# A change to a kernel

A Trainium2 kernel in raw Bass. Each change is traced through the code before it is run; then its result is given, and at the end why.

## The inputs

From the reference program:

~~~python
kernel_name = 'mk_conv_preact_d4_conv_nchw1024_r2_3c9fa2'
~~~

The reference program's inputs, by name, type and shape:

~~~text
x: float32 [8, 512, 32, 32]
L0_conv_conv_w: float32 [512, 537]
L0_conv_conv_b: float32 [512]
L1_conv_in_proj_w: float32 [1536, 512]
L1_conv_in_proj_b: float32 [1536]
L1_conv_dw_w: float32 [512, 1, 3]
L1_conv_dw_b: float32 [512]
L1_conv_dbc_w: float32 [34, 512]
L1_conv_dbc_b: float32 [34]
L1_conv_A_log: float32 [2, 8]
L1_conv_Dparam: float32 [2]
L1_conv_mobius: float32 [2, 4]
L1_conv_out_proj_w: float32 [512, 512]
L1_conv_out_proj_b: float32 [512]
L2_conv_weight: float32 [512, 512]
L2_conv_bias: float32 [512, 1]
L3_conv_weight: float32 [512, 512]
L3_conv_bias: float32 [512, 1]
~~~

## The kernel

This version passes the check below. Parts that the changes do not touch are left out, as marked.

~~~python
from contextlib import ExitStack
import numpy as np
import concourse.bass as bass
from concourse import mybir
F32, F16, I32 = mybir.dt.float32, mybir.dt.float16, mybir.dt.int32
ALU, ACT, AX = mybir.AluOpType, mybir.ActivationFunctionType, mybir.AxisListType
P = 128
B, C, H, W = 8, 512, 32, 32
N = H * W
KC = C // P
HALF = 512
NT = N // P
S, HEADS = 8, 2
DH = C // HEADS
J = 1 + 2 * S
ROW = DH + J
# ... lines 17 to 26 left out
def constants():
    v = np.arange(P)
    parts = {}
    parts["ident"] = np.eye(P)
    parts["upto"] = v[:, None] <= v[None, :]
    parts["after"] = v[:, None] > v[None, :]
    same8 = (v[:, None] // T8) == (v[None, :] // T8)
    parts["same8"] = same8
    parts["after8"] = same8 & (v[:, None] > v[None, :])
    parts["group_mean"] = ((v[:, None] // 16) == (v[None, :] // 16)) / 16.0
    parts["ones"] = np.ones((P, P))
    blocks = [(s, size) for size in (128, 64, 32, 16) for s in range(0, P, size)]
    left, right = np.zeros((P, HEADS, G)), np.zeros((P, HEADS, G))
    keep = np.ones((P, HEADS))
    for h in range(HEADS):
        groups = [g for g in range(G) if g != FAR_GROUP[h]]
        for g, (s, size) in zip(groups, blocks):
            left[s:s + size // 2, h, g] = 1
            right[s + size // 2:s + size, h, g] = 1
        left[:, h, FAR_GROUP[h]] = right[:, h, FAR_GROUP[h]] = 1
        keep[FAR_GROUP[h] * S:(FAR_GROUP[h] + 1) * S, h] = 0
    parts["left"], parts["right"] = left, right
    parts["off_left"], parts["off_right"] = BIG * (1 - left), BIG * (1 - right)
    parts["keep"] = keep
    parts["within8"] = (v[:, None] % T8) <= np.arange(T8)[None, :]
    parts["eq8"] = (v[:, None] % T8) == np.arange(T8)[None, :]
    parts["block16"] = (v[:, None] // T8) == np.arange(P // T8)[None, :]
    n = np.arange(N).reshape(NT, P).T
    y, x = n // W, n % W
    inside = np.zeros((P, NT, 5, 5))
    for r in range(5):
        for c in range(5):
            inside[:, :, r, c] = ((y + r - 2 >= 0) & (y + r - 2 < H) & (x + c - 2 >= 0) & (x + c - 2 < W))
    parts["inside"] = inside
# ... lines 61 to 66 stand in the diff
        a = np.asarray(a, np.float32).reshape(P, -1)
        at[name] = (pos, a.shape[1])
        pos += a.shape[1]
        cols.append(a)
    return at, np.concatenate(cols, axis=1)
def build(nc, d):
    at, packed = constants()
    with ExitStack() as ctx:
        def sb(name, shape, dt=F32):
            return ctx.enter_context(nc.sbuf_tensor(name, shape, dt))
        def sem(name):
            return ctx.enter_context(nc.semaphore(name))
        w_hi = {"L0": sb("w0_hi", [P, KC, C], F16), "in": sb("win_hi", [P, KC, 3 * C], F16),
                "L2": sb("w2_hi", [P, KC, C], F16), "L3": sb("w3_hi", [P, KC, C], F16)}
        w_lo = {"L0": sb("w0_lo", [P, KC, C], F16), "in": sb("win_lo", [P, KC, 3 * C], F16),
                "L2": sb("w2_lo", [P, KC, C], F16), "L3": sb("w3_lo", [P, KC, C], F16)}
        w_corr = sb("w_corr", [P, C], F16)
        w_out = sb("w_out", [P, KC, C])
        w_dbc = sb("w_dbc", [P, KC, HEADS * J])
        cst = sb("cst", [P, packed.shape[1]])
        def const(name):
            o, n = at[name]
            return cst[:, o:o + n]
        ident, upto, after, same8, after8 = map(const, ("ident", "upto", "after", "same8", "after8"))
        X = (sb("x_even", [P, KC, N]), sb("x_odd", [P, KC, N]))
        buf_a = sb("buf_a", [P, KC * N])
        buf_b = sb("buf_b", [P, KC * N + 16])
        gate = sb("gate", [P, KC, N])
        res = sb("res", [P, KC, N])
        rows = sb("rows", [P, HEADS * NT * ROW])
        work = sb("work", [P, 2 * N])
        work2 = sb("work2", [P, 7 * DH])
        scan_tmp = sb("scan_tmp", [P, 2 * NT * T8 * S])
        mv = sb("mv", [P, 2, NT, G])
        mv8 = sb("mv8", [P, NT, T8])
        md8 = sb("md8", [P, NT * T8])[:, :]
        gam = sb("gam", [S, HEADS, NT])
        a_col = sb("a_col", [S, HEADS])
        sm = sb("sm", [P, 8, 16])
        bn = [sb(f"bn{g}", [P, KC, 2, 6]) for g in range(4)]
        st = [sb(f"st{g}", [P, KC, 6]) for g in range(4)]
        shift = sb("shift", [P, 2, KC])
        minus_half = sb("minus_half", [P, 1])[:, :]
# ... lines 110 to 115 stand in the diff
        norm_row = sb("norm_row", [NT, P])[:, :]
        zero_pad = sb("zero_pad", [2, REACH])[:, :]
        def pair(t):
            v = t[:, 0:KC * N].bitcast(F16).rearrange("p (a k n) -> p a k n", a=2, k=KC)
            return v[:, 0], v[:, 1]
        a_hi, a_lo = pair(buf_a)
        b_hi, b_lo = pair(buf_b)
        gn_hi_of = (a_hi, a_hi, b_hi, b_hi)
        gn_lo_of = (a_lo, a_lo, b_lo, b_lo)
        conv_in = buf_b[:, 0:KC * (N + 2)].rearrange("p (b n) -> p b n", b=KC)
        conv_out = res[:, 2:4, :]
        yscan = buf_b[:, 0:KC * N].rearrange("p (h c d) -> p h c d", h=HEADS, c=NT)
        rows4 = rows[:, :].rearrange("p (h t r) -> p h t r", h=HEADS, t=NT)
        ytok = [rows[:, h * NT * ROW:h * NT * ROW + NT * DH].rearrange("p (t d) -> p t d", t=NT)
                for h in range(HEADS)]
        gram = rows[:, 0:NT * PITCH].rearrange("p (t w) -> p t w", t=NT)
        near = rows[:, NT * PITCH:NT * (PITCH + 2 * REACH + 1)].rearrange("p (t j) -> p t j", t=NT)
        near_shifts = bass.AP(near.tensor, near.offset, [list(near.ap[0]), [2 * REACH + 1, NT], [W, 5], [1, 5]])
        factors = rows[:, NT * (PITCH + 2 * REACH + 1):NT * (PITCH + 2 * REACH + 1) + 2 * NT * TAPS] \
            .rearrange("p (a t k) -> p a t k", a=2, t=NT)
        corr_tok = work2[:, 3 * HALF:3 * HALF + NT * TAPS].rearrange("p (t k) -> p t k", t=NT)
        arg8 = scan_tmp[:, 0:NT * T8 * S].rearrange("p (a s) -> p a s", s=S)
        mvc = scan_tmp[:, NT * T8 * S:].rearrange("p (c t s) -> p c t s", c=NT, t=T8)
        corr3 = scan_tmp[:, 0:NT * 96].rearrange("p (t a k) -> p t a k", t=NT, a=3)
        def scratch(z):
            v = X[1 - z][:, :, :].rearrange("p k n -> p (k n)")
            return [v[:, a * N:(a + 1) * N] for a in range(4)]
        mmat = work[:, 0:N]
        diag = work[:, N:2 * N]
        normed = work[:, :].rearrange("p (b n) -> p b n", b=2)
        tmp = work2[:, 0:3 * HALF].rearrange("p (b n) -> p b n", b=3)
        diag_room = scan_tmp[:, NT * 96:NT * 96 + 2 * P].rearrange("p (b n) -> p b n", b=2)
        hst = work2[:, :].rearrange("p (c d) -> p c d", c=7)
        bdbc_sb = sb("bdbc_sb", [P, HEADS * J])
        ps = [ctx.enter_context(nc.psum_tensor(f"bank{i}", [P, HALF], F32)) for i in range(8)]
        gn_ps = [ps[7][:, 2 * KC * g:2 * KC * (g + 1)].rearrange("p (k a) -> p k a", k=KC) for g in range(4)]
        norm_ps = ps[7][0:NT, P:2 * P]
        shift_ps = ps[6]
        gram_bank = (1, 2, 5, 6)
        gram_ps = lambda t: ps[gram_bank[t // 2]][:, (t % 2) * WIN:(t % 2 + 1) * WIN]
        tok_banks = ((4, 5), (6, 3))
        yt_bank = ((5, 6), (3, 4), (3, 3), (4, 4))
        dh_bank = lambda c: (5, 6, 0, 5)[c // 2]
        factor_bank = ((3, 5), (5, 3))
        in_bank = (3, 4, 6, 1, 2, 1, 2, 1, 2, 1, 4, 5, 6, 3, 2, 1, 4, 5) + (2, 1) * 3
        out_bank = (0, 1, 2, 5, 6, 0, 3, 4)
        l2_bank = (3, 4, 0, 1, 2, 5, 3, 4)
        l0_bank = (0, 1, 2, 5, 3, 4, 0, 1)
        l3_bank = (2, 5, 3, 4, 0, 1, 2, 5)
# ... lines 165 to 170 stand in the diff
        WI = {"L0": 0, "in": 1, "L2": 2, "L3": 3}
        names = """w_in_L0 w_in_in w_in_L2 w_in_L3 w_hi_L0 w_hi_in w_hi_L2 w_hi_L3 w_lo_L0 w_lo_in w_lo_rest
            w_sc_in w_max w_maxc w_maxt w_maxr w_maxb w_scl w_corrz mob_in par_in rest_in cst_in score_out score_in0 score_in1
            p_abcd p_sqrt p_count p_zero p_score p_rank a_in a_exp x_in x_out early_in
            pad_zero pad_out gram_mm gram_d norm_t norm_max norm_pow norm_row norm_out norm_in norm_m gram_ev gram_pad
            gram_out0 gram_out1 gram_out2 gram_out3 gram_in corr_msk corr_t corr_cp corr_lo
# ... lines 177 to 183 stand in the diff
                   gram_mm=NT, gram_d=NT, norm_t=1, norm_max=2, norm_pow=2, norm_row=1, norm_out=16, norm_in=16, norm_m=2, gram_ev=NT,
                   gram_pad=5, gram_out0=16, gram_out1=16, gram_out2=16, gram_out3=16, gram_in=16 * NT, corr_msk=1, corr_t=2, corr_cp=2, corr_lo=2,
                   l0_done=8, l0_evac=8, l0_add_pool=4, l0_add_dve=4, in_done=24, in_evac=24, out_done=8, out_evac=8, out_add=8,
                   l2_done=8, l2_add=8, l3_done=8, l3_add=8,
                   conv_pad=1, conv_mac=3 * KC, conv_act=KC, tok_mm=KC, tok_ev=KC, dbc_mm=1, sp_z=2,
                   sp_dve=10, sp_act=2, row_ready=1, scattered0=16 * NT, scattered1=16 * NT, scanrows0=16, scanrows1=16,
# ... lines 190 to 196 stand in the diff
                    f"gn_bias{g}": 1, f"gn_hi{g}": KC, f"gn_norm{g}": KC, f"gn_split{g}": KC}
        CMP_STEPS = 3 + 2 * NT - 1 + 1
        SCORES = 5 + 2 * 14
        def wait(eng, name, m, n):
            if n:
                eng.wait_ge(s[name], m * per[name] + n)
        def images(eng, image):
            image(0, 0)
            with eng.Fori(0, (B - 2) // 2) as j:
                image(2 * j + 1, 1)
                image(2 * j + 2, 0)
            image(B - 1, 1, True)
        def l0_added(eng, m, u):
            wait(eng, "l0_add_pool", m, (u + 2) // 2)
            wait(eng, "l0_add_dve", m, (u + 1) // 2)
        def half_of(u):
            o, half = divmod(u, 2)
            return o, slice(half * HALF, (half + 1) * HALF)
        def out_unit_of(u):
            half, o = divmod(u, KC)
            return o, slice(half * HALF, (half + 1) * HALF)
        def in_unit_at(q):
            part, u = divmod(q, 8)
            return (part,) + half_of(u)
        def is_first(m):
# ... lines 222 to 234 left out
        cmp_room = flat(gate)[:, 6 * C:6 * C + N // 2]
        score_col = md8[:, 0:HEADS * NT]
        counts = sm[:, 0:3, :]
        mob = sb("mob", [P, 40])
        rank_sum = sb("rank_sum", [P, HEADS * NT])
        wmax = sb("wmax", [P, 17])
        @block.sync
        def _(eng):
# ... lines 243 to 246 left out
            for k in range(KC):
                eng.dma_start(X[0][:, k, :], d["x"][0, k * P:(k + 1) * P, :]).then_inc(s["x_in"], 16)
# ... lines 249 to 254 left out
            eng.dma_start(bass.AP(d_norm.tensor, d_norm.offset, [[N + REACH, 2], [1, REACH]]), zero_pad).then_inc(s["pad_out"], 16)
# ... lines 256 to 258 left out
            def correlation(m):
                wait(eng, "gram_pad", m, 5)
                def band_in(pair):
                    wait(eng, f"gram_out{pair}", m, 16)
                    for t in (2 * pair, 2 * pair + 1):
                        band = bass.AP(d_gram.tensor, d_gram.offset + t * P * PITCH, [[PITCH + 1, P], [W, 5], [1, 5]])
                        eng.dma_start(corr_tok[:, t, :].rearrange("p (r c) -> p r c", r=5), band).then_inc(s["gram_in"], 16)
                def norms_around():
                    wait(eng, "norm_row", m, 1)
                    eng.dma_start(d_norm[0, REACH:REACH + N].rearrange("(t p) -> t p", t=NT), norm_row).then_inc(s["norm_out"], 16)
                    wait(eng, "norm_out", m, 16)
                    around = bass.AP(d_norm.tensor, d_norm.offset, [[1, P], [P, NT], [1, 2 * REACH + 1]])
                    eng.dma_start(near, around).then_inc(s["norm_in"], 16)
                for pair in range(NT // 2):
                    wait(eng, "gram_ev", m, 2 * pair + 2)
                    eng.dma_start(d_gram[2 * pair:2 * pair + 2].rearrange("t p w -> p t w"),
                                  gram[:, 2 * pair:2 * pair + 2, :]).then_inc(s[f"gram_out{pair}"], 16)
                    if pair:
                        band_in(pair - 1)
                if is_first(m):
                    norms_around()
                    band_in(NT // 2 - 1)
                else:
                    band_in(NT // 2 - 1)
                    norms_around()
            def image(m, z, last=False):
                first = is_first(m)
                def early(k):
                    eng.dma_start(normed[:, k % 2, :], d["x"][bass.ds(m + 1, 1), k * P:(k + 1) * P, :].rearrange("a p n -> (a p) n")).then_inc(s["early_in"], 16)
                if not (first or last):
                    wait(eng, "gn_split1", m, KC)
                    early(0)
                    early(1)
                    wait(eng, "gn_raw0", m + 1, 4)
                    early(2)
                    early(3)
# ... lines 295 to 309 stand in the diff
                    eng.dma_start(d["out"][bass.ds(m, 1), k * P:(k + 1) * P, :].rearrange("a p n -> (a p) n"), X[z][:, k, :]).then_inc(s["x_out"], 16)
            correlation(0)
            eng.wait_ge(s["p_score"], SCORES)
            for h in range(HEADS):
                eng.dma_start(d_score[h], score_col[:, NT * h:NT * h + NT]).then_inc(s["score_out"], 16)
            eng.wait_ge(s["score_out"], 16 * HEADS)
            for h in range(HEADS):
                eng.dma_start(score_rows[h], d_score[h].rearrange("p q -> (p q)").unsqueeze(0).broadcast_to([P, N])).then_inc(s[f"score_in{h}"], 16)
            eng.wait_ge(s["w_lo_L0"], KC + 1)
            weights("L2")
            weights("L3")
            images(eng, image)
            eng.wait_ge(s["x_out"], B * per["x_out"])
        @block.gpsimd
        def _(eng):
            eng.memset(corr_stage, 0.0).then_inc(s["w_corrz"], 1)
            eng.memset(zero_pad, 0.0).then_inc(s["pad_zero"], 1)
            eng.memset(minus_half, -0.5).then_inc(s["half_in"], 1)
            eng.wait_ge(s["half_in"], 1)
            def rstd(m, g):
                wait(eng, f"gn_var{g}", m, 3)
                eng.tensor_tensor(st[g][:, :, 4], st[g][:, :, 3], minus_half.broadcast_to([P, KC]), ALU.pow).then_inc(s[f"gn_rstd{g}"], 1)
            def chunk_rstd(m, g, k):
                wait(eng, f"gn_var{g}", m, 4 * k + 3)
                eng.tensor_tensor(st[g][:, k:k + 1, 4], st[g][:, k:k + 1, 3], minus_half, ALU.pow).then_inc(s[f"gn_rstd{g}"], 1)
            def pads(m):
                eng.memset(gram[:, :, 0:2], 0.0).then_inc(s["gram_pad"], 1)
                eng.memset(gram[:, :, 2 + WIN:PITCH], 0.0).then_inc(s["gram_pad"], 1)
                eng.memset(gram[:, 0, 2:2 + 64], 0.0).then_inc(s["gram_pad"], 1)
                eng.memset(gram[:, NT - 1, 2 + WIN - 64:2 + WIN], 0.0).then_inc(s["gram_pad"], 1)
                eng.memset(corr3[:, :, :, TAPS:], 0.0).then_inc(s["gram_pad"], 1)
            def norms(m):
                for half in range(2):
                    wait(eng, "norm_max", m, half + 1)
                    c = slice(half * NT // 2, (half + 1) * NT // 2)
                    eng.tensor_tensor(square[:, 1, c], square[:, 0, c], minus_half.broadcast_to([P, NT // 2]), ALU.pow).then_inc(s["norm_pow"], 1)
            def l0_add(m, z, u):
                o, c = half_of(u)
                wait(eng, "l0_evac", m, u + 1)
                eng.tensor_tensor(X[z][:, o, c], X[z][:, o, c], tmp[:, u % 3, :], ALU.add).then_inc(s["l0_add_pool"], 1)
# ... lines 350 to 355 stand in the diff
                    eng.wait_ge(s["w_lo_in"], KC)
                else:
                    wait(eng, "l3_done", m - 1, 8)
                eng.nop(nofuse=True)
                eng.memset(conv_in[:, :, 0:N + 2:N + 1], 0.0).then_inc(s["conv_pad"], 1)
                l0_added(eng, m, 7)
                eng.nop(nofuse=True)
                eng.memset(hst, 0.0).then_inc(s["h_zero"], 1)
                wait(eng, "row_ready", m, 1)
                wait(eng, "tok_ev", m, KC)
                eng.nop(nofuse=True)
                for h in range(HEADS):
                    if h and not (first or last):
                        rstd(m + 1, 0)
                    if first:
                        eng.wait_ge(s["p_rank"], h + 1)
                        eng.nop(nofuse=True)
# ... lines 373 to 378 stand in the diff
                    eng.tensor_tensor(diag.rearrange("p (c b t) -> p c b t", c=NT, t=T8),
# ... lines 380 to 396 stand in the diff
                    wait(eng, "yt_mm", m, 2 * KC)
                    eng.nop(nofuse=True)
                    pads(m + 1)
                    rstd(m, 2)
                    norms(m + 1)
                    rstd(m, 3)
                    l0_adds(m + 1, 1 - z)
                    rstd(m + 1, 1)
                else:
                    for g in (2, 3):
                        for k in range(KC):
                            chunk_rstd(m, g, k)
            rstd(0, 0)
            pads(0)
            norms(0)
            def in_low(n):
                k, v = wchunks["in"][n]
                eng.wait_ge(s["w_hi_in"], n + 1)
                eng.tensor_tensor(w_lo["in"][:, k, :], v, w_hi["in"][:, k, :], ALU.subtract).then_inc(s["w_lo_in"], 1)
            in_low(0)
            l0_add(0, 0, 0)
            in_low(1)
            l0_add(0, 0, 2)
            in_low(2)
            l0_add(0, 0, 4)
# ... lines 422 to 426 left out
        def _(eng):
# ... lines 428 to 432 left out
                eng.dma_start(par[:, col:col + n], d[name]).then_inc(s["par_in"], 16)
            eng.dma_start(par[:, TAP:TAP + 3 * KC], d["taps"]).then_inc(s["par_in"], 16)
            eng.dma_start(bdbc_sb[:, :], d["bdbc"].broadcast_to([P, HEADS * J])).then_inc(s["par_in"], 16)
            eng.dma_start(mob[:, 24:40], d["alog"].broadcast_to([P, 16])).then_inc(s["a_in"], 16)
            eng.dma_start(par[:, 56:58], d["dpar"].broadcast_to([P, 2])).then_inc(s["a_in"], 16)
            for h in range(HEADS):
                eng.dma_start(a_col[:, h:h + 1], d["alog_col"][h]).then_inc(s["a_in"], 16)
            eng.wait_ge(s["p_abcd"], 3)
            act(mob[:, 20:22], mob[:, 18:20], ACT.Sqrt).then_inc(s["p_sqrt"], 1)
            scale = lambda name: par[:, SCL + WI[name]:SCL + WI[name] + 1]
            def l0_weights():
                eng.wait_ge(s["w_scl"], 4)
                for k, v in wchunks["L0"]:
                    act(w_hi["L0"][:, k, :], v, ACT.Copy, scale=scale("L0")).then_inc(s["w_hi_L0"], 1)
                for t in range(NT):
                    a, z = (64 if t == 0 else 0), (WIN - 64 if t == NT - 1 else WIN)
                    wait(eng, "gram_mm", 0, (t | 1) + 1)
                    act(gram[:, t, 2 + a:2 + z], gram_ps(t)[:, a:z], ACT.Copy).then_inc(s["gram_ev"], 1)
                for r in range(3):
                    act(w_corr[32 * r:32 * r + 32, :], corr_stage[32 * r:32 * r + 32, :], ACT.Copy, scale=par[32 * r:32 * r + 32, SCL:SCL + 1]).then_inc(s["w_hi_L0"], 1)
            def inv(name):
                return par[:, INV + WI[name]:INV + WI[name] + 1]
            def normalize(m, g, k, x, by_chunk=False):
                if k == 0 or by_chunk:
                    wait(eng, f"gn_bias{g}", m, k + 1 if by_chunk else 1)
# ... lines 458 to 465 stand in the diff
                act(normed[:, k % 2, :], x[:, k, :], ACT.Identity, bias=st[g][:, k, 5:6], scale=st[g][:, k, 4:5]).then_inc(s[f"gn_norm{g}"], 1)
            def in_weights(n):
                eng.wait_ge(s["w_scl"], 8)
                k, v = wchunks["in"][n]
                act(v, v, ACT.Copy, scale=scale("in")).then_inc(s["w_sc_in"], 1)
                eng.wait_ge(s["w_sc_in"], n + 1)
                act(w_hi["in"][:, k, :], v, ACT.Copy).then_inc(s["w_hi_in"], 1)
            def rest_weights():
                eng.wait_ge(s["w_scl"], 12)
                for name in ("L2", "L3"):
                    for k, v in wchunks[name]:
                        act(w_hi[name][:, k, :], v, ACT.Copy, scale=scale(name)).then_inc(s["w_hi_" + name], 1)
            def shifts_copy(m, half):
                wait(eng, "corr_t", m, half + 1)
                act(corr[0:96, half * HALF:(half + 1) * HALF], shift_ps[0:96, :], ACT.Copy).then_inc(s["corr_cp"], 1)
            def l0_evac(m, u):
                o, _ = half_of(u)
                wait(eng, "l0_done", m, u + 1)
                if u >= 3:
                    l0_added(eng, m, u - 3)
                act(tmp[:, u % 3, :], ps[l0_bank[u]][:, :], ACT.Relu, bias=par[:, B0 + o:B0 + o + 1], scale=inv("L0")).then_inc(s["l0_evac"], 1)
            def out_evac(m, u):
                o, _ = out_unit_of(u)
                wait(eng, "out_done", m, u + 1)
# ... lines 490 to 492 left out
            def in_evac(m, q):
# ... lines 494 to 501 left out
                if part == 1:
                    wait(eng, "in_evac", m, q + 1)
                    act(dst, dst, ACT.Silu).then_inc(s["silu2"], 1)
# ... lines 505 to 513 left out
            def image(m, z, last=False):
                first = is_first(m)
# ... lines 516 to 521 left out
                def first_tap(k):
                    if first:
# ... lines 524 to 527 left out
                        act(conv_out[:, k % 2, :], conv_in[:, k, 1:N + 1], ACT.Identity, bias=par[:, BCONV + k:BCONV + k + 1],
# ... lines 529 to 553 left out
                if first:
# ... lines 555 to 568 left out
                def scan_factors(h):
                    for half in range(2):
                        wait(eng, "fac_tp", m, 4 * h + half + 1)
                        act(pT[:, half * HALF:(half + 1) * HALF], ps[factor_bank[h][0] + half][:, :], ACT.Copy,
                            scale=const("keep")[:, h:h + 1]).then_inc(s["fac_ptq"], 1)
# ... lines 574 to 576 left out
                def scan_y(h, j):
                    wait(eng, "y_mm", m, 4 * h + j + 1)
                    act(yscan[:, h, 2 * j:2 * j + 2, :], ps[3 + j % 2][:, :].rearrange("p (c d) -> p c d", c=2),
                        ACT.Copy).then_inc(s["y_ev"], 1)
# ... lines 581 to 598 left out
                if first:
# ... lines 600 to 605 left out
                elif not last:
# ... lines 607 to 625 left out
                if not last:
# ... lines 627 to 664 left out
        def _(eng):
# ... lines 666 to 684 left out
            xs, ys = const("grid")[:, 0:NT], const("grid")[:, NT:2 * NT]
# ... lines 686 to 725 left out
            def scales(first, n, rnd, between=None):
# ... lines 727 to 733 left out
                scl = par[:, SCL + first:SCL + first + n].bitcast(I32)
                invs = par[:, INV + first:INV + first + n].bitcast(I32)
                eng.tensor_copy(par[:, SCL + first:SCL + first + n], ps[7][:, 0:n]).then_inc(s["w_scl"], 1)
# ... lines 737 to 799 left out
            def split(m, g, k, last=False):
                wait(eng, f"gn_hi{g}", m, k + 1)
                wait(eng, f"gn_norm{g}", m, k + 1)
                hi, lo = (a_hi, a_lo) if g == 3 and last else (gn_hi_of[g], gn_lo_of[g])
                TT(lo[:, k, :], normed[:, k % 2, :], hi[:, k, :], ALU.subtract).then_inc(s[f"gn_split{g}"], 1)
            def input_stats(m, z):
                wait(eng, "x_in", m, per["x_in"])
# ... lines 807 to 831 left out
            scales(0, 1, 0, lambda: split(0, 0, 0))
            split(0, 0, 1)
            score_step(0)
            score_step(1)
            split(0, 0, 2)
            score_step(2)
            split(0, 0, 3)
# ... lines 839 to 858 left out
            def small_factors():
# ... lines 860 to 865 left out
                for h in range(HEADS):
                    TS(deq8[:, h, :], const("eq8"), par[:, 56 + h:57 + h], None, ALU.mult)
            cmp_row = cmp_room.bitcast(F16).rearrange("p (n t) -> p n t", t=NT)
            def rank_step(h, t):
# ... lines 870 to 893 left out
                if t == NT - 1:
# ... lines 895 to 899 left out
                    eng.tensor_copy(rank[:, h, :], own).then_inc(s["p_rank"], 1)
# ... lines 901 to 914 left out
            def largest(m, half):
                c = slice(half * NT // 2, (half + 1) * NT // 2)
# ... lines 917 to 921 left out
            def corr_factors(m):
                wait(eng, "norm_in", m, 16)
                TT(factors[:, 0].rearrange("p t (r c) -> p t r c", r=5),
                   near_shifts,
                   const("inside").rearrange("p (t r c) -> p t r c", t=NT, r=5), ALU.mult).then_inc(s["norm_m"], 1)
# ... lines 927 to 933 left out
            def corr_low(m, half):
                wait(eng, "corr_cp", m, half + 1)
                c = slice(half * HALF, (half + 1) * HALF)
# ... lines 937 to 965 left out
            def image(m, z, last=False):
                first = is_first(m)
                for k in range(KC):
                    if first and k == 1:
                        rest_scales()
                    if first:
# ... lines 972 to 978 left out
                    if not first:
                        TS(dst, src[:, 1:N + 1], w[1], par[:, BCONV + k:BCONV + k + 1], ALU.mult, ALU.add).then_inc(s["conv_mac"], 1)
                    wait(eng, "conv_mac", m, 3 * k + 1)
                    STT(dst, src[:, 0:N], w[0], dst, ALU.mult, ALU.add).then_inc(s["conv_mac"], 1)
                    wait(eng, "conv_mac", m, 3 * k + 2)
                    STT(dst, src[:, 2:N + 2], w[2], dst, ALU.mult, ALU.add).then_inc(s["conv_mac"], 1)
                if first:
                    ranks(1)
                if not (first or last):
# ... lines 988 to 1020 left out
                if first:
                    ranks(8)
                if not (first or last):
# ... lines 1024 to 1027 left out
                if first:
# ... lines 1029 to 1034 left out
                if not (first or last):
# ... lines 1036 to 1039 left out
                def gated(n, k, half):
                    wait(eng, "yt_mm", m, n + 1)
                    wait(eng, "silu2", m, 8)
                    wait(eng, "in_evac", m, 16 + 2 * k + 2)
                    c = slice(half * HALF, (half + 1) * HALF)
                    TT(gate[:, k, c], ps[yt_bank[k][half]][:, :], gate[:, k, c], ALU.mult).then_inc(s["y_gate"], 1)
                    wait(eng, "y_gate", m, n + 1)
                    TT(gate[:, k, c], gate[:, k, c], res[:, k, c], ALU.add).then_inc(s["y_res"], 1)
# ... lines 1048 to 1051 left out
                if first:
# ... lines 1053 to 1055 left out
                if first:
                    variance(m + 1, 0)
                elif not last:
                    split(m + 1, 0, 0)
                gated(6, 2, 1)
                gated(7, 3, 1)
                if first:
                    bias(m + 1, 0)
                elif not last:
                    split(m + 1, 0, 1)
                if last:
                    last_layers(m, z)
                    return
                for u in range(8):
                    out_unit(m, z, u)
                    if first and 2 < u < 7:
                        split(m + 1, 0, u - 3)
                    if u == 0 and not first:
                        split(m + 1, 0, 2)
                    if u == 2 and not first:
                        split(m + 1, 0, 3)
# ... lines 1077 to 1092 left out
                for k in range(KC):
                    diagonal_of(m + 1, k)
                    gram_evac(m + 1, 4 + k)
                    split(m, 2, k)
# ... lines 1097 to 1117 left out
                split(m, 3, 0)
                split(m, 3, 1)
                l0_unit(m + 1, 1 - z, 0)
                l0_unit(m + 1, 1 - z, 1)
                split(m, 3, 2)
                l0_unit(m + 1, 1 - z, 2)
                split(m, 3, 3)
# ... lines 1125 to 1133 left out
                for u in range(1, 4):
                    add_unit(m, z, u, 3)
                    split(m + 1, 1, u - 1)
                split(m + 1, 1, 3)
                for u in range(4, 8):
                    add_unit(m, z, u, 3)
            def last_layers(m, z):
                for u in range(8):
                    if u == 7:
                        split(m, 2, 0)
# ... lines 1144 to 1149 left out
                split(m, 2, 1)
                chunk_bias(m, 2, 3)
                split(m, 2, 2)
                split(m, 2, 3)
                for u in range(8):
# ... lines 1155 to 1160 left out
                    if 5 <= u < 7:
                        split(m, 3, u - 5, True)
                chunk_bias(m, 3, 3)
                split(m, 3, 2, True)
                split(m, 3, 3, True)
# ... lines 1166 to 1170 left out
            def scan_masks(m, h):
# ... lines 1172 to 1175 left out
                left = const("left").rearrange("p (h g) -> p h g", h=HEADS)[:, h]
                right = const("right").rearrange("p (h g) -> p h g", h=HEADS)[:, h]
                TT(mv[:, 0], dtg, left.unsqueeze(1).broadcast_to([P, NT, G]), ALU.mult).then_inc(s["fac_mv"], 1)
                TT(mv[:, 1], dtg, right.unsqueeze(1).broadcast_to([P, NT, G]), ALU.mult).then_inc(s["fac_mv"], 1)
                TT(mv8[:, :, :], dt.unsqueeze(2).broadcast_to([P, NT, T8]),
                   const("within8").unsqueeze(1).broadcast_to([P, NT, T8]), ALU.mult).then_inc(s["fac_mv"], 1)
                TT(mvc[:, :, :, :], cst_c.unsqueeze(2).broadcast_to([P, NT, T8, S]),
                   const("eq8").unsqueeze(1).unsqueeze(3).broadcast_to([P, NT, T8, S]), ALU.mult).then_inc(s["fac_mv"], 1)
            def scan_factors(m, h, z):
# ... lines 1185 to 1188 left out
                wait(eng, "dh_mm", m, 4 * h)
# ... lines 1190 to 1202 left out
                for half in range(2):
                    c = slice(4 * half, 4 * half + 4)
# ... lines 1205 to 1215 left out
                TT(m8, m8, const("within8").unsqueeze(1).broadcast_to([P, NT, T8]), ALU.mult).then_inc(s["fac_8"], 1)
                wait(eng, "fac_8", m, 5 * h + 4)
                TT(m8, m8, deq8[:, h, :].unsqueeze(1).broadcast_to([P, NT, T8]), ALU.add).then_inc(s["fac_8"], 1)
            def scan_states(m, h):
                far = FAR_GROUP[h] * S
                hp = slice(far, far + S)
                if h == 0:
                    wait(eng, "h_zero", m, 1)
                else:
                    wait(eng, "y_mm", m, 4 * h)
                for c in range(NT - 1):
                    wait(eng, "dh_mm", m, 4 * h + c // 2 + 1)
# ... lines 1228 to 1236 left out
                for half in range(2):
                    wait(eng, "mm_m", m, 2 * h + half + 1)
                    c = slice(half * HALF, (half + 1) * HALF)
# ... lines 1240 to 1269 left out
            split(0, 1, 0)
            maxima("L3", [v for _, v in wchunks["L3"]][0:2], 13)
            split(0, 1, 1)
            maxima("L3", [v for _, v in wchunks["L3"]][2:4], 15)
            split(0, 1, 2)
            split(0, 1, 3)
            images(eng, image)
        @block.tensor
        def _(eng):
# ... lines 1279 to 1281 left out
            def exchange(rnd, n):
# ... lines 1283 to 1285 left out
                mm(ps[7][:, 0:n], const("ones")[0:n, :], par[0:n, WMAX:WMAX + n], True, True).then_inc(s["w_maxb"], 1)
            def gn_sum(m, g):
                wait(eng, f"gn_stat{g}", m, per[f"gn_stat{g}"])
                mm(gn_ps[g], const("group_mean"), st[g][:, :, 0:2], True, True).then_inc(s[f"gn_sum{g}"], 1)
            def chunk_sum(m, g, k):
# ... lines 1291 to 1293 left out
                mm(gn_ps[g][:, k, :], const("group_mean"), st[g][:, k, 0:2], True, True).then_inc(s[f"gn_sum{g}"], 1)
            def passes(wname, col, g, k, c, bank, start, stop, last=False):
                oc = slice(col * P, (col + 1) * P)
                his, los = (a_hi, a_lo) if g == 3 and last else (gn_hi_of[g], gn_lo_of[g])
# ... lines 1298 to 1301 left out
            def gram_of(m, between=None):
                if is_first(m):
                    for k in range(KC):
                        wait(eng, "gn_split0", m, k + 1)
                        for t in range(NT):
                            a, z = (64 if t == 0 else 0), (WIN - 64 if t == NT - 1 else WIN)
                            tok, win = slice(t * P, (t + 1) * P), slice(t * P - 64 + a, t * P - 64 + z)
# ... lines 1309 to 1314 left out
                for t in range(NT):
                    a, z = (64 if t == 0 else 0), (WIN - 64 if t == NT - 1 else WIN)
                    tok, win = slice(t * P, (t + 1) * P), slice(t * P - 64 + a, t * P - 64 + z)
# ... lines 1318 to 1345 left out
            def layer(m, stage, bank_ready, after_second=None, after_fifth=None, last=False):
                banks = (l2_bank, l3_bank)[stage - 2]
                for k in range(KC):
                    wait(eng, f"gn_split{stage}", m, k + 1)
                    for u in range(4):
# ... lines 1351 to 1353 left out
                        ins = passes(f"L{stage}", o, stage, k, c, banks[u], k == 0, k == KC - 1, last)
                        if k == KC - 1:
                            ins.then_inc(s[f"l{stage}_done"], 1)
                    if last and k == 0:
# ... lines 1358 to 1360 left out
                for u in range(4, 8):
                    o, c = half_of(u)
                    bank_ready(u)
                    for k in range(KC):
                        ins = passes(f"L{stage}", o, stage, k, c, banks[u], k == 0, k == KC - 1, last)
# ... lines 1366 to 1368 left out
                    if last and stage == 2:
                        if 4 <= u < 7:
                            chunk_sum(m, 3, u - 4)
            def image(m, z, last=False):
                first = is_first(m)
                pfac, qfac, pT, qT = scratch(z)
                def in_step(q, k):
                    part, o, c = in_unit_at(q)
                    if k == 0:
                        if q < 5 and q != 2 and not first:
# ... lines 1379 to 1383 left out
                    if q == 0:
                        wait(eng, "gn_split1", m, k + 1)
                        if first:
# ... lines 1387 to 1397 left out
                def tokens(k):
                    wait(eng, "conv_act", m, k + 1)
                    if first and k == 0:
                        eng.wait_ge(s["rest_in"], 32)
                    if k == 0:
                        wait(eng, "in_evac", m, 2)
                        if not first:
# ... lines 1405 to 1420 left out
                if first:
# ... lines 1422 to 1430 left out
                if not (first or last):
                    gn_sum(m + 1, 0)
                filler(4)
                def scan_sums(h):
# ... lines 1435 to 1438 left out
                    offl = const("off_left").rearrange("p (h g) -> p h g", h=HEADS)[:, h].unsqueeze(1).broadcast_to([P, NT, G])
                    offr = const("off_right").rearrange("p (h g) -> p h g", h=HEADS)[:, h].unsqueeze(1).broadcast_to([P, NT, G])
# ... lines 1441 to 1447 left out
                    mm(b7[0:S, 320:328], const("ones")[:, 0:S], r[:, :, DH], True, True).then_inc(s["fac_mm"], 1)
# ... lines 1449 to 1455 left out
                def factor_rows(h, a):
# ... lines 1457 to 1461 left out
                    if h and a == 1:
                        wait(eng, "y_ev", m, 4)
# ... lines 1464 to 1469 left out
                def scan_inner(h):
# ... lines 1471 to 1478 left out
                    for c in range(NT - 1):
# ... lines 1480 to 1485 left out
                        if c % 2 == 1 or c == NT - 2:
                            ins.then_inc(s["dh_mm"], 1)
                def scan_y(h):
                    r = rows4[:, h]
                    for c in range(NT):
                        j = c // 2
                        wait(eng, "m_ev", m, 2 * h + 2)
                        if j >= 2:
                            wait(eng, "y_ev", m, 4 * h + j - 1)
                        out = ps[3 + j % 2][:, (c % 2) * DH:(c % 2 + 1) * DH]
                        ins = mm(out, mmat[:, c * P:(c + 1) * P], r[:, c, 0:DH], True, c == 0)
                        if c > 0:
                            wait(eng, "h_st", m, 7 * h + c)
                            ins = mm(out, qT[:, c * P:(c + 1) * P], hst[:, c - 1, :], False, True)
                        if c % 2 == 1:
                            ins.then_inc(s["y_mm"], 1)
                scan_sums(0)
                piece(6)
                factor_rows(0, 0)
                piece(2)
                factor_rows(0, 1)
                scan_inner(0)
                scan_sums(1)
                filler(1)
                scan_y(0)
                factor_rows(1, 0)
                piece(2)
                factor_rows(1, 1)
                scan_inner(1)
                piece(6)
                scan_y(1)
                def y_chunk(k, half):
                    if k == 0 and half == 0:
# ... lines 1519 to 1525 stand in the diff
                        ins = eng.transpose(ps[yt_bank[k][half]][:, (t % 4) * P:(t % 4 + 1) * P],
                                            ytok[k // 2][:, t, (k % 2) * P:(k % 2 + 1) * P], ident)
                    ins.then_inc(s["yt_mm"], 1)
                def out_part(u, k):
                    o, c = out_unit_of(u)
                    return mm(ps[out_bank[u]][:, :], w_out[:, k, o * P:(o + 1) * P], gate[:, k, c], k == 0, k == KC - 1)
                for k in (0, 1):
                    y_chunk(k, 0)
                    y_chunk(k, 1)
                piece(1)
                wait(eng, "in_evac", m, 23)
                for k in (0, 1):
                    wait(eng, "y_res", m, 2 * k + 1)
                    out_part(0, k)
                    out_part(2, k)
                piece(3)
                out_part(3, 0)
                out_part(3, 1)
                wait(eng, "in_evac", m, 24)
                out_part(1, 0)
                out_part(1, 1)
                y_chunk(2, 0)
                y_chunk(3, 0)
                wait(eng, "y_res", m, 4)
                out_part(4, 0)
                out_part(4, 1)
                if first:
                    gn_sum(m + 1, 0)
                wait(eng, "y_res", m, 5)
                out_part(0, 2)
                out_part(1, 2)
                wait(eng, "y_res", m, 6)
# ... lines 1558 to 1563 left out
                wait(eng, "y_res", m, 7)
                out_part(4, 2)
                wait(eng, "y_res", m, 8)
                out_part(4, 3).then_inc(s["out_done"], 1)
                for u in range(5, 8):
                    if u == 5:
                        wait(eng, "out_evac", m, 1)
                    else:
                        wait(eng, "y_gate", m, u + 1)
# ... lines 1573 to 1575 left out
                    if last:
                        chunk_sum(m, 2, u - 5)
                if not last:
                    wait(eng, "out_evac", m, 5)
                    gram_of(m + 1, lambda: gn_sum(m, 2))
                def l2_bank_ready(u):
                    if u < 3:
                        wait(eng, "out_evac", m, (7, 8, 6)[u])
                    elif u < 6:
                        if not last:
# ... lines 1586 to 1588 left out
                if first:
                    eng.wait_ge(s["w_lo_rest"], 2 * KC)
                layer(m, 2, l2_bank_ready, after_fifth=None if last else lambda: norm_rows(m + 1), last=last)
                if not last:
# ... lines 1593 to 1611 left out
                def l3_bank_ready(u):
                    if last:
# ... lines 1614 to 1618 left out
                layer(m, 3, l3_bank_ready, after_second=None if last else lambda: gn_sum(m + 1, 1), last=last)
# ... lines 1620 to 1650 left out
def kernel(**inputs):
    import concourse.bacc as bacc
    from concourse.bass_utils import run_bass_kernel_spmd as run
    g = {k: np.asarray(v) for k, v in inputs.items()}
# ... lines 1655 to 1658 left out
    arrays = {
        "x": g["x"].reshape(B, C, N),
# ... lines 1661 to 1677 left out
    for name, a in arrays.items():
        feed["in_" + name] = a = np.ascontiguousarray(a)
        d[name] = nc.dram_tensor("in_" + name, a.shape, mybir.dt.from_np(a.dtype), kind="ExternalInput").ap()
    d["out"] = nc.dram_tensor("out_x", (B, C, N), F32, kind="ExternalOutput").ap()
# ... lines 1682 to 1684 left out
~~~

## The check

Each version is built for the chip and then run in the instruction-level simulator with its race detector on. The run must end, and the outputs must be finite and agree with the reference within bounds. A version can fail by a data race, a semaphore race, a deadlock, NaN or inf, wrong values, a read of memory that it has not written, or a refusal by the build. The simulator fills memory that was never written with NaN and refuses most reads of bytes that still belong to an earlier tile.

## Change 1, to the kernel above

~~~diff
--- before.py
+++ after.py
@@ -61,6 +61,7 @@
     step = np.arange(W - 1, dtype=np.float32) / np.float32(W - 1)
     line = np.concatenate([np.float32(-1) * (np.float32(1) - step) + step, [np.float32(1)]]).astype(np.float32)
     parts["grid"] = np.concatenate([line[x], line[y]], axis=1)
+    parts["token"] = np.repeat(n[:, :, None], 2, axis=2).astype(np.int32).view(np.float32)
     at, cols = {}, []
     pos = 0
     for name, a in parts.items():
@@ -110,6 +111,7 @@
         par = sb("par", [P, 64])
         corr = sb("corr", [P, 2 * HALF], F16)
         rank = sb("rank", [P, HEADS, NT], I32)
+        order = sb("order", [P, HEADS, NT, 2], I32)
         deq8 = sb("deq8", [P, HEADS, T8])
         amat = sb("amat", [P, HEADS, S])
         square = sb("square", [P, 2, NT])
@@ -165,6 +167,7 @@
         d_gram = nc.dram_tensor("d_gram", (NT, P, PITCH), F32, kind="Internal").ap()
         d_norm = nc.dram_tensor("d_norm", (1, N + 2 * REACH), F32, kind="Internal").ap()
         d_scan = [nc.dram_tensor(f"d_scan{h}", (N, ROW), F32, kind="Internal").ap() for h in range(HEADS)]
+        d_order = [nc.dram_tensor(f"d_order{h}", (N, 2), I32, kind="Internal").ap() for h in range(HEADS)]
         d_score = [nc.dram_tensor(f"d_score{h}", (P, NT), F32, kind="Internal").ap() for h in range(HEADS)]
         d_y = [nc.dram_tensor(f"d_y{h}", (N, DH), F32, kind="Internal").ap() for h in range(HEADS)]
         B0, BIN, BCONV, BOUT, BL2, BL3, TAP, WMAX, SCL, INV = 0, 4, 16, 20, 24, 28, 32, 44, 48, 52
@@ -177,7 +180,7 @@
             l0_done l0_evac l0_add_pool l0_add_dve in_done in_evac out_done out_evac out_add l2_done l2_add l3_done l3_add
             conv_pad conv_mac conv_act tok_mm tok_ev dbc_mm sp_z sp_dve sp_act row_ready scattered0 scattered1 scanrows0 scanrows1
             fac_mv fac_mm fac_arg fac_exp fac_gam fac_pq fac_8 fac_diag fac_tp fac_ptq mm_m m_ev dh_mm h_zero h_st y_mm y_ev y_out0 y_out1 y_in00 y_in01 y_in10 y_in11
-            yt_mm y_gate y_res silu2 half_in""".split()
+            yt_mm y_gate y_res silu2 half_in order_out order_in""".split()
         gn_names = [f"gn_{what}{g}" for g in range(4) for what in ("raw", "stat", "sum", "var", "rstd", "bias", "hi", "norm", "split")]
         s = {n: sem(n) for n in names + gn_names}
         per = dict(x_in=16 * KC, early_in=16 * KC, x_out=16 * KC,
@@ -190,7 +193,7 @@
                    fac_mv=8, fac_mm=2 * HEADS, fac_arg=3 * HEADS, fac_exp=3 * HEADS, fac_gam=HEADS, fac_pq=3 * HEADS,
                    fac_8=5 * HEADS, fac_diag=HEADS, fac_tp=4 * HEADS, fac_ptq=4 * HEADS, mm_m=2 * HEADS,
                    m_ev=2 * HEADS, dh_mm=4 * HEADS, h_zero=1, h_st=7 * HEADS, y_mm=4 * HEADS, y_ev=4 * HEADS,
-                   y_out0=64, y_out1=64, y_in00=8 * NT, y_in01=8 * NT, y_in10=8 * NT, y_in11=8 * NT, yt_mm=2 * KC, y_gate=2 * KC, y_res=2 * KC, silu2=8)
+                   y_out0=16 * NT, y_out1=16 * NT, y_in00=16, y_in01=16, y_in10=16, y_in11=16, yt_mm=2 * KC, y_gate=2 * KC, y_res=2 * KC, silu2=8)
         for g in range(4):
             offset = 1 if g >= 2 else 0
             per |= {f"gn_raw{g}": 3 * KC, f"gn_stat{g}": 2 + offset, f"gn_sum{g}": 1, f"gn_var{g}": 3 + offset, f"gn_rstd{g}": 1,
@@ -295,15 +298,26 @@
                 for h in range(HEADS):
                     wait(eng, f"scattered{h}", m, 16 * NT)
                     eng.dma_start(rows4[:, h], d_scan[h].rearrange("(c p) r -> p c r", p=P)).then_inc(s[f"scanrows{h}"], 16)
-                for h in range(HEADS):
-                    for j in range(4):
-                        wait(eng, "y_ev", m, 4 * h + j + 1)
-                        eng.dma_start(d_y[h].rearrange("(c p) r -> p c r", p=P)[:, 2 * j:2 * j + 2, :],
-                                      yscan[:, h, 2 * j:2 * j + 2, :]).then_inc(s[f"y_out{h}"], 16)
+                if first:
+                    for h in range(HEADS):
+                        eng.wait_ge(s["order_out"], 16 * NT * (h + 1))
+                        eng.dma_start(order[:, h], d_order[h].rearrange("(c p) r -> p c r", p=P)).then_inc(s["order_in"], 16)
+                def y_load(h):
+                    wait(eng, f"y_out{h}", m, 16 * NT)
+                    for half in range(2):
+                        t = slice(half * NT // 2, (half + 1) * NT // 2)
+                        eng.dma_start(ytok[h][:, t, :], d_y[h].rearrange("(t p) r -> p t r", p=P)[:, t, :]).then_inc(s[f"y_in{h}{half}"], 16)
+                def x_load(k):
+                    eng.dma_start(X[1 - z][:, k, :], d["x"][bass.ds(m + 1, 1), k * P:(k + 1) * P, :].rearrange("a p n -> (a p) n")).then_inc(s["x_in"], 16)
+                y_load(0)
                 if not last:
+                    wait(eng, "dh_mm", m, 4 * HEADS)
+                    for k in range(KC - 1):
+                        x_load(k)
                     wait(eng, "y_mm", m, 4 * HEADS)
-                    for k in range(KC):
-                        eng.dma_start(X[1 - z][:, k, :], d["x"][bass.ds(m + 1, 1), k * P:(k + 1) * P, :].rearrange("a p n -> (a p) n")).then_inc(s["x_in"], 16)
+                    x_load(KC - 1)
+                y_load(1)
+                if not last:
                     correlation(m + 1)
                 for k in range(KC):
                     wait(eng, "l3_add", m, 2 * k + 2)
@@ -350,6 +364,10 @@
             def l0_adds(m, z):
                 for u in range(0, 8, 2):
                     l0_add(m, z, u)
+            def order_out(h, tiles):
+                for t in tiles:
+                    eng.indirect_dma_start(d_order[h], bass.IndirectOffsetOnAxis(ap=rank[:, h, t:t + 1], axis=0),
+                                           const("token")[:, 2 * t:2 * t + 2].bitcast(I32), None).then_inc(s["order_out"], 16)
             def image(m, z, last=False):
                 first = is_first(m)
                 if first:
@@ -373,6 +391,8 @@
                     for t in range(NT):
                         eng.indirect_dma_start(d_scan[h], bass.IndirectOffsetOnAxis(ap=rank[:, h, t:t + 1], axis=0),
                                                rows4[:, h, t, :], None).then_inc(s[f"scattered{h}"], 16)
+                    if first:
+                        order_out(0, range(5 * h, 5 + 3 * h))
                 def diagonal(h):
                     wait(eng, "fac_8", m, 5 * h + 5)
                     wait(eng, "m_ev", m, 2 * h)
@@ -380,17 +400,23 @@
                                       md8[:, :].rearrange("p (c t) -> p c t", c=NT).unsqueeze(2).broadcast_to([P, NT, 16, T8]),
                                       const("block16").unsqueeze(1).unsqueeze(3).broadcast_to([P, NT, 16, T8]),
                                       ALU.mult).then_inc(s["fac_diag"], 1)
-                def gather(h):
-                    wait(eng, f"y_out{h}", m, 64)
-                    wait(eng, "y_mm", m, 4 * (h + 1))
+                def y_scatter(h, j):
+                    wait(eng, "y_ev", m, 4 * h + j + 1)
                     eng.nop(nofuse=True)
-                    for t in range(NT):
-                        eng.indirect_dma_start(ytok[h][:, t, :], None, d_y[h],
-                                               bass.IndirectOffsetOnAxis(ap=rank[:, h, t:t + 1], axis=0)).then_inc(s[f"y_in{h}{2 * t // NT}"], 16)
+                    for c in (2 * j, 2 * j + 1):
+                        eng.indirect_dma_start(d_y[h], bass.IndirectOffsetOnAxis(ap=order[:, h, c, 0:1], axis=0),
+                                               yscan[:, h, c, :], None).then_inc(s[f"y_out{h}"], 16)
                 diagonal(0)
+                if first:
+                    order_out(1, range(NT))
+                    eng.wait_ge(s["order_in"], 16 * HEADS)
+                y_scatter(0, 0)
+                y_scatter(0, 1)
                 diagonal(1)
-                gather(0)
-                gather(1)
+                y_scatter(0, 2)
+                y_scatter(0, 3)
+                for j in range(4):
+                    y_scatter(1, j)
                 if first:
                     rstd(m + 1, 0)
                 if not last:
@@ -458,8 +484,8 @@
                 if k == 0 and g == 0:
                     wait(eng, "x_in", m, per["x_in"])
                 if k == 0 and g == 2:
-                    wait(eng, "y_out0", m, 64)
-                    wait(eng, "y_out1", m, 64)
+                    wait(eng, "y_out0", m, 16 * NT)
+                    wait(eng, "y_out1", m, 16 * NT)
                 act((a_hi if g == 3 and by_chunk else gn_hi_of[g])[:, k, :], x[:, k, :], ACT.Identity, bias=st[g][:, k, 5:6], scale=st[g][:, k, 4:5]).then_inc(s[f"gn_hi{g}"], 1)
                 if k >= 2:
                     wait(eng, f"gn_split{g}", m, k - 1)
@@ -1519,7 +1545,7 @@
                         wait(eng, "h_st", m, 7 * HEADS)
                     if k == 1 and half == 0:
                         wait(eng, "y_ev", m, 4 * HEADS)
-                    wait(eng, f"y_in{k // 2}{half}", m, 8 * NT)
+                    wait(eng, f"y_in{k // 2}{half}", m, 16)
                     if k >= 2:
                         wait(eng, "y_gate", m, (3, 4, 5, 6)[2 * half + k - 2])
                     for t in range(4 * half, 4 * half + 4):
~~~

### Trace

1. Hunks in order.
- `constants`: new part "token", [P, NT, 2] int32 viewed as F32, 16 columns of `cst`.
- Buffers: `order` [P, HEADS, NT, 2] I32 in SBUF. DRAM: `d_order[h]` (N, 2).
- Semaphores: `order_out`, `order_in`. Per-image counts: `y_out0/1` becomes 128, `y_in**` becomes 16.
- Sync: the `d_y` stores go; `order` loads, `y_load` and `x_load` (split around `dh_mm` and `y_mm`) come.
- Pool: `order_out(h, tiles)` scatters and `y_scatter(h, j)` replace `gather(h)`; `diagonal(1)` now follows two `y_scatter` calls.
- ACT: the waits before g == 2 become `16 * NT`. PE: the wait on `y_in` becomes 16.

2. Indices. Is `order` the inverse of `rank`? "token" at (p, t) is `n[p, t]` = 128t + p. `order_out` writes it to row `rank[p, h, t]` of `d_order[h]`. The load "(c p) r -> p c r" puts row 128c + p at `order[p, h, c]`, so it names the token at sorted place 128c + p. `rows4` is loaded from `d_scan` by the same pattern, so `yscan[p, h, c]` belongs to that token. `y_scatter` writes it to `d_y[token]`, and `y_load` reads row 128t + p into `ytok[h][p, t]`. Sample: token 130 (p=2, t=1) with rank 300 is stored in row 300, read back at p=44, c=2, scattered to row 130, and loaded at p=2, t=1. The values agree.

3. Operands. `repeat` returns a contiguous array, so the int32 to F32 view is legal and keeps the bits. The DMA source is bitcast to I32 and the destination is I32, so no cast arises. The offsets are [P, 1] I32, the same form as `rank[:, h, t:t + 1]`. `order` adds 128 bytes per partition and "token" 64; the whole total rests on lines left out, and this growth is small.

4. Who writes each new source before its first read? `order_out(0, …)` stands after `p_rank` >= h + 1. Calls: h=0 gives `range(0, 5)`, h=1 gives `range(5, 8)`, together eight tiles. `order_out(1, range(NT))` follows `p_rank` >= 2. Pool reads `order` after `order_in` >= 32, which is all of both loads. `yscan` is read after `y_ev` >= 4h + j + 1. These are closed.

5. Reuse of `rows`. `ytok[0]` lies in head 0's part of `rows`. The old gather waited on `y_mm` 4(h+1); does the new load lose that? `y_load(0)` waits for all 128 of `y_out0`, the last scatter waited on `y_ev` 4, and that ACT copy waited on `y_mm` 4. The last head-0 matmul reading `r[:, c, 0:DH]` is therefore complete. For head 1 the chain is `y_out1`, `y_ev` 8, `y_mm` 8. `yscan` is in `buf_b`; ACT overwrites it at g == 2 only after `y_out0` and `y_out1` reach 128 each, so all scatter reads are over.

6. The early `x_load`. X[1 - z] slices are `pfac, qfac, pT, qT`. After `scan_inner(1)`, the printed `scan_y(1)` reads only `qT`, slice 3. Slices 0 to 2 load after `dh_mm` 8, the last matmul of `scan_inner(1)`; the Trainium skill's TensorE page says matmuls complete in program order, so earlier PE reads are over. Slice 3 loads after `y_mm` 8. Consumers of `x_in` wait for the full 64 where printed. The body of `scan_inner` is left out, but its `dh_mm` ends it.

7. Deadlock? Sync holds at `order_out` 256 until Pool passes `diagonal(0)`, which needs `fac_8` 5 from head 0's rows; `scanrows0` was issued by Sync before that point. Pool then holds at `order_in` 32, which Sync supplies. `y_scatter(0, 1)` needs `y_ev` 2; PE's `scan_y(0)` precedes `scan_inner(1)`, so it needs nothing from `diagonal(1)`. Sync's `y_load(0)` needs `y_scatter(0, 3)`, which sits behind `diagonal(1)`, whose inputs are `fac_8` 10 and `m_ev` 2. No cycle shows in printed lines.

8. Counts per stream. `y_out0` gets 4 × 2 × 16 = 128 per image and every waiter asks for the whole. Each `y_in` semaphore has one DMA of 16 per image. `order_in` is waited on once, at its full 32. What about `order_out`? Its increments total 16 × 16 = 256, and Sync does `eng.wait_ge(s["order_out"], 16 * NT * (h + 1))`: 128 for h=0, 256 for h=1. The first is an intermediate threshold on one semaphore fed by two sets of DMAs.

9. Can head 1's DMAs be in flight at the wait for 128? Pool issues eight head-0 DMAs, then `diagonal(0)`, then the eight head-1 DMAs. Between them Pool waits on `fac_8` 5 and `m_ev` 0 (no wait). Neither follows from completion of the `order_out` DMAs: `fac_8` comes from `scanrows0`, gated by `scattered0`, a different semaphore. Nothing makes `order_out(1, …)` wait for Sync's first wait, nor for 128 to arrive. Sync before it waits on `scattered0` and `scattered1` only.

10. By numbers: suppose seven head-0 DMAs have landed (112) and the eighth, tile 7, has posted 10 of 16. Head 1's tile 0 may post 6 from faster engines, giving 128 while head 0's tile 7 is incomplete. The Trainium skill's DMA page describes exactly this: two DMAs in flight sharing a semaphore can fill the count early, each of the 16 engines finishing on its own, and one queue does not order completions. The wait is thus one that different increments can meet. Its consequence is that the load of `order[:, 0]` may read rows of `d_order[0]` still in flight.

11. Does a later line rescue it? The second wait, 256, covers only the load of `order[:, 1]`; the load for h=0 has been issued by then. Comparable printed streams use separate semaphores: `scattered0` and `scattered1` on the same Pool queue, `gram_out0` to `gram_out3`, `score_in0` and `score_in1`. No line closes the suspicion.

12. Weighing. Permutation, reuse of `rows` and `yscan`, the x loads and progress all hold on printed lines. The remaining fault is the 128 threshold on `order_out`, met in image 0. In practice head 0's DMAs probably land well before `diagonal(0)` ends, so values would likely come out right, but the order is not enforced and a race detector should report the shared semaphore. Forecast: a semaphore race at Sync's first wait on `order_out`, with a data race on `d_order[0]` as its consequence.

Verdict before the run: it fails with a semaphore race (chance of passing: 23 in 100).

### Result

The version failed with a semaphore race.

~~~text
SemaphoreRace: SP (I-118) waits for semaphore $214 order_out >= 128, which can be met by Pool (I-544) (incremented it to 96), Pool (I-547) (incremented it to 112), Pool (I-550) (incremented it to 128) and also by Pool (I-550) (incremented it to 128), Pool (I-555) (incremented it to 144), Pool (I-558) (incremented it to 160): on hardware the wait may pass after either.
~~~

## Trying a fix

Steps 8 to 10 found this fault: SP (I-118) is the wait for 128 on `order_out`; I-555 and I-558, reaching 144 and 160, are head 1 increments. A repair must ask for all 256 before either load, since no partial count identifies a head.

~~~diff
--- before.py
+++ after.py
@@ -300,6 +300,6 @@
                     eng.dma_start(rows4[:, h], d_scan[h].rearrange("(c p) r -> p c r", p=P)).then_inc(s[f"scanrows{h}"], 16)
                 if first:
+                    eng.wait_ge(s["order_out"], 16 * NT * HEADS)
                     for h in range(HEADS):
-                        eng.wait_ge(s["order_out"], 16 * NT * (h + 1))
                         eng.dma_start(order[:, h], d_order[h].rearrange("(c p) r -> p c r", p=P)).then_inc(s["order_in"], 16)
                 def y_load(h):
~~~

Sixteen scatters make exactly 256 increments, so no other increment can meet the wait. Pool issues all sixteen before it waits on `order_in`, and Sync already had to reach 256 for head 1, so no new cycle arises. No semaphore or buffer is added. The remaining risk is a second fault hidden by the early stop, likely in the moved x loads or y scatters; printed orderings favour a pass. Chance of passing: 82 in 100.

The patched version passed the check.

The pass confirms that a wait for all 256 increments ends the semaphore race, and no second fault showed; the patched version was not run on a chip. The patch cures the fault. It gives up letting head 0's load of `order` start while head 1's `order_out` scatters are in flight, in image 0 only. One semaphore per head, as `scattered0` and `scattered1` have, would keep that overlap (not run), so the try goes too far in saying that a repair must ask for all 256 before either load.

## Why change 1 failed

The deciding rule is for a wait for at least a count. An increment that the wait did not count is safe when it is ordered after the wait, or after the increments that the wait counted. Head 1's scatters are ordered after neither. Step 10 cites the Trainium skill's DMA page for the mechanism.

Before the change there was no `order_out`: the gather used `rank` directly, and its `y_out` waits asked for the whole of each head's own semaphore.

A chip could be harmed: the load of `order[:, 0]` could read unfinished rows of `d_order[0]`, and `y_scatter` would use them as row offsets (not run).

The trace in hindsight. The forecast of a semaphore race was right, and steps 8 to 10 decided it. The example in step 10 recounts: 112 + 10 + 6 = 128.

Step 9's statement that `fac_8` comes from `scanrows0`, and the claim in step 6 about `scan_inner`, rest partly on left-out lines. Step 12's view that head 0's DMAs probably land in time is a guess.

The patched version keeps the inverse permutation, the early `x_load`, the reuse of `rows` and the new Pool order, so its pass bears out these four in the simulator. It does not show where `fac_8` comes from, nor when head 0's DMAs land on a chip. The message does not report the data race on `d_order[0]` that step 12 added as a consequence; the patched wait removes the ground for it as well.

To carry over. When a change lets two groups of DMAs increment one semaphore, check each wait for less than the full total: unless something holds back the later group until that wait has passed or the earlier group has landed, its increments can meet the wait while an earlier DMA is still in flight.
